# A change to a kernel

A Trainium2 kernel in raw Bass. Each change is traced through the code before it is run; then its result is given, and at the end why.

## The inputs

The reference program's inputs, by name, type and shape:

~~~text
L0_attn_resid: float32 [4, 512, 512]
L0_attn_Wq: float32 [512, 512]
L0_attn_Wk: float32 [512, 128]
L0_attn_Wv: float32 [512, 128]
L0_attn_Wo: float32 [512, 512]
L0_ffn_W_gate: float32 [1376, 512]
L0_ffn_W_up: float32 [1376, 512]
L0_ffn_W_down: float32 [512, 1376]
~~~

## The kernel

This version passes the check below. Parts that the changes do not touch are left out, as marked.

~~~python
from contextlib import ExitStack
import concourse.bass as bass
from concourse import mybir
F32 = mybir.dt.float32
F32R = mybir.dt.float32r
BF16 = mybir.dt.bfloat16
AXIS = mybir.AxisListType
ALU = mybir.AluOpType
ACT = mybir.ActivationFunctionType
P = 128
B, T, D = 4, 512, 512
NKV, GROUP, DH = 8, 4, 16
F = 1376
TT, KC = T // P, D // P
QT = D // P
KVW = NKV * DH
FT = -(-F // P)
FW = [min(P, F - P * f) for f in range(FT)]
FIRST = (D + 2 * KVW) // (2 * P)
SCALE = float(DH) ** -0.5
EPS = 1e-5
MASKED = -1.0e30
LOWEST = -3.0e38
CHUNK_N = [T - P * c for c in range(TT)]
CHUNK_AT = [sum(CHUNK_N[:c]) for c in range(TT + 1)]
HEADS_OF = [T // n for n in CHUNK_N]
# ... lines 27 to 35 stand in the diff
ROWS_M = ROWS + 2
RING = 6
DMA = 16
N_ROPE = 1 + QT
HALF = DH // 2
PAIR_HEADS = P // HALF
PV_AT = {(1, 1): (-1, (2, 3)), (3, 3): (0, (0, 1))}
# ... lines 43 to 46 left out
def pieces_at(units):
    at, done = {}, {}
    for place, (kind, k, first) in enumerate(units):
        steps = [gap(first + n) for n in range(1 if kind in "TU" else 4)]
        for piece in range(4):
            at.setdefault(steps[min(piece, len(steps) - 1)], []).append((place, kind, k, piece))
        done[steps[-1]] = (place, kind, k)
    return at, done
QKV_UNITS = [("R", 0, 0), ("R", 1, 5), ("R", 2, 10), ("R", 3, 15), ("R", 4, 20), ("V", 0, 25), ("U", 0, 30)]
NEXT_T = [("T", 0, 32), ("T", 1, 34), ("T", 2, 36), ("T", 3, 38)]
LAST_UNITS = [("W", 0, 10), ("W", 1, 15), ("W", 2, 20), ("W", 3, 25), ("T", 0, 33), ("T", 1, 35), ("T", 2, 37),
# ... lines 58 to 66 stand in the diff
REST_STEP = (3, PAIR_AT[0] + 4, PAIR_AT[0] + 7, PAIR_AT[1] + 4, PAIR_AT[1] + 7)
PRE_REST = (3, 6, 8)
PRE_STEPS = PAIR_STEPS
LO_SLOT = {7: 0, 14: 1, 15: 2, 22: 3, 25: 4}
NEXT_XT = {26: 0, 27: 1, 29: 2, 31: 3}
LAST_XT = {26: 0, 28: 1, 29: 2, 30: 3}
LAST_O = {26: 5, 30: 6}
# ... lines 74 to 79 left out
                19: [(1, 3)]}
O_LOAD = {9: [(2, 0)], 10: [(2, 1)], 11: [(2, 2), (2, 3)], 13: [(3, 0)], 14: [(3, 1)], 15: [(3, 2), (3, 3)]}
W_DONE = 10
STATS_AFTER, MEAN_AFTER, NORMAL_AFTER = 1, 2, 3
FFN_LOAD, FFN_HI, FFN_LO = (2, 3, 6, 7), 19, 25
def masked_by_max(n, heads):
# ... lines 86 to 99 stand in the diff
    def __init__(self, nc, ctx):
        def sb(name, shape, dt=F32):
            return ctx.enter_context(nc.sbuf_tensor(name, shape, dt))
        def sem(name):
            return ctx.enter_context(nc.semaphore(name))
        sb("front", [P, 96])
        self.wo = [sb(f"wo_{p}", [P, KC, D], F32R) for p in ("hi", "lo")]
# ... lines 107 to 134 left out
def load_o_chunk(sp, d, to, b, t, c):
    o = d["o"][b].rearrange("g (j s w) t -> s (g j) w t", j=GROUP, s=2)[0]
    heads, at = slice(P // DH * c, P // DH * (c + 1)), slice(P * t, P * (t + 1))
    sp.dma_start(to.o_in[:, t % 2, c], o[heads, :, at]).then_inc(to.o_loaded[t % 2], DMA)
    sp.dma_start(to.inverse[:, t % 2, c], d["inverse"][b, heads, at].unsqueeze(1).broadcast_to(
# ... lines 140 to 146 left out
def ctx_high(act, to, b, t, parts):
    act.wait_ge(to.ctx_scaled, TT * b + t + 1)
    act.copy(parts[0][:], to.o_in[:, t % 2]).then_inc(to.ctx_hi_ready, 1)
# ... lines 150 to 168 left out
def row_sums(d, b):
    return d["o"][b].rearrange("g (j s w) (k t) -> s w (g j) k t", j=GROUP, s=2, k=TT)[1, 0]
def row_inverses(d, b):
    return d["inverse"][b].rearrange("h (k t) -> (h k) t", k=TT)
def phase_1(nc, d, to):
    with ExitStack() as ctx:
        def sb(name, shape, dt=F32):
            return ctx.enter_context(nc.sbuf_tensor(name, shape, dt))
        def psum(name, shape):
            return ctx.enter_context(nc.psum_tensor(name, shape, F32))
        def sem(name):
            return ctx.enter_context(nc.semaphore(name))
        ident = to.ident
        mask_q = sb("mask_q", [P, GROUP, P], BF16)
# ... lines 183 to 196 left out
        v_next = sb("v_next", [P, TT, KVW])
        v_ones = sb("v_ones", [P, TT, NKV, 2 * DH])
        q_rows = [sb(f"q_rows{r}", [ROWS_M, GROUP, T], BF16) for r in range(RING)]
        k_rows = [sb(f"k_rows{r}", [ROWS_M, T], BF16) for r in range(RING)]
        probs = sb("probs", [P, 2, GROUP, CHUNK_AT[TT]])
        o_sb = sb("o_sb", [P, 2, T])
# ... lines 203 to 210 stand in the diff
        rstd = sb("rstd", [P, TT])
        carrier = sb("carrier", [P, 2, TT])
        w_raw = probs[:].rearrange("p r j t -> p (r j t)")[:, 0:KC * (D + 2 * KVW)].rearrange("p (c n) -> p c n", c=KC)
        ps_s = psum("ps_s", [P, S_BANKS, T])
        ps_t = psum("ps_t", [P, S_BANKS, T])
        ps_o = psum("ps_o", [P, T])
        ps_d = psum("ps_d", [P, T])
        def dense_bank(unit):
            if isinstance(unit, int) and unit < PRE_DENSE and unit % PRE_BANKS:
                return ps_t[:, unit % PRE_BANKS - 1]
            return ps_d[:]
# ... lines 222 to 235 left out
        dense_ready = sem("dense_ready")
        dense_evacuated = sem("dense_evacuated")
# ... lines 238 to 241 left out
        r_top_ready = sem("r_top_ready")
        r_lo_ready = sem("r_lo_ready")
        r_stored = [sem(f"r_stored{k}") for k in range(N_ROPE)]
        v_ready = sem("v_ready")
        rows_staged = [sem(f"rows_staged{r}") for r in range(RING)]
        scores_ready = sem("scores_ready")
# ... lines 248 to 253 stand in the diff
        probs_masked = sem("probs_masked")
        pv_done = sem("pv_done")
        o_evacuated = sem("o_evacuated")
        wo_loaded = sem("wo_loaded")
        wo_hi_ready = sem("wo_hi_ready")
        wo_split = sem("wo_split")
# ... lines 260 to 265 left out
        LAST_UNIT0 = UNIT0[B - 1]
        R_STORE = (2 * PARTS * DMA,) + (PARTS * DMA,) * QT
        ROW_DMAS = 2 * PARTS * DMA
        def o_tile(b, g):
            if isinstance(b, int) and b == B - 1 and g == NKV - 1:
# ... lines 271 to 276 left out
        def r_unit(b, k):
            return UNIT0[b - 1] + k if b else KC + k
# ... lines 279 to 299 left out
        def _(sp):
# ... lines 301 to 304 left out
            for at, name, width in ((D, "wk", KVW), (0, "wq", D), (D + KVW, "wv", KVW)):
                sp.dma_start(w_raw[:, :, at:at + width],
                             d[name].rearrange("(c p) n -> p c n", p=P)).then_inc(w_loaded[name], DMA)
            sp.dma_start(cos[:], d["cos"]).then_inc(tables_loaded, DMA)
            sp.dma_start(sin[:], d["sin"]).then_inc(tables_loaded, DMA)
            sp.dma_start(d["wo_raw"], d["wo"]).then_inc(raw_copied, DMA)
            def copy_raw(n):
                name = ("wg", "wu", "wd")[n // 4]
                rows = d[name].shape[0] // 4
                at = slice(rows * (n % 4), rows * (n % 4 + 1))
# ... lines 315 to 321 stand in the diff
                    sp.wait_ge(r_stored[1 + g // 2], R_STORE[1] * (b + 1))
                    sp.wait_ge(r_stored[2 + g // 2], R_STORE[1] * (b + 1))
                r = n % RING
                heads = d["q_parts"][b, GROUP * g:GROUP * (g + 1)]
                at = 0
                for part in range(PARTS):
                    times = PARTS - part
                    rows = slice(at, at + DH * times)
                    if "k" in tiles:
                        sp.dma_start(k_rows[r][rows], d["k_parts"][b, g, part].unsqueeze(0).broadcast_to(
                            [times, DH, T])).then_inc(rows_staged[r], DMA)
                    if "q" in tiles:
                        sp.dma_start(q_rows[r][rows], heads[:, 0:times].rearrange("j p w t -> (p w) j t")
# ... lines 335 to 345 stand in the diff
                to_dram = d["o"][b, g] if g >= 0 else d["o"][b - 1, NKV - 1]
                sp.dma_start(to_dram, o_tile(b, g)).then_inc(to.last_o_stored if last else o_stored[g % 2], DMA)
            def load_sums(b):
                for stored in o_stored:
                    sp.wait_ge(stored, DMA * NKV // 2 * (b + 1))
                sp.dma_start(sums[:], row_sums(d, b)).then_inc(sums_loaded, DMA)
# ... lines 352 to 366 left out
            def prepare_batch_0(slot):
                if slot in FFN_LOAD:
                    c = FFN_LOAD.index(slot)
                    if c == 0:
                        sp.wait_ge(dense_ready, LAST_UNIT0)
                    for at, name in ((0, "wg_raw"), (FIRST * P, "wu_raw")):
                        sp.dma_start(w_lo[:, c, at:at + FIRST * P].bitcast(F32),
# ... lines 374 to 378 left out
                if slot == W_DONE + 1 + TT * t and 0 <= t < TT - 2:
                    sp.wait_ge(dense_evacuated, w_unit(t) + 1)
                    load_residual(sp, d, to, 0, t + 2)
            def iteration(b, has_next):
                for slot in range(TT * NKV):
                    g, i = slot // TT, slot % TT
                    n = NKV * b + g
# ... lines 386 to 393 left out
                    if i == 0 and n + 3 < GROUPS:
                        stage_rows((n + 3) // NKV, (n + 3) % NKV, n + 3)
                    if i == 1 and n + 1 < GROUPS:
# ... lines 397 to 409 left out
                if not has_next:
                    store_o(b, NKV - 1)
            sp.wait_ge(rows_cleared, RING)
# ... lines 413 to 424 left out
            for r, stored in enumerate(o_stored):
                sp.wait_ge(stored, DMA * (NKV // 2 * B - r))
            for k, stored in enumerate(r_stored):
# ... lines 428 to 430 left out
        def _(pool):
# ... lines 432 to 435 left out
            pool.memset(ident_b[:], 0.0)
# ... lines 437 to 439 left out
            for tile in (ident, ident_b):
# ... lines 441 to 445 left out
            nc.gpsimd.affine_select(out=mask_q[:], in_=mask_q[:], compare_op=ALU.is_ge, fill=MASKED, base=0,
                                    pattern=[[0, GROUP], [-1, P]], channel_multiplier=1).then_inc(consts_ready, 1)
            pool.wait_ge(consts_ready, 1)
            def layernorm_scale(b, tiles=slice(0, TT)):
# ... lines 450 to 467 left out
            def rotate_keys(b, s):
                r = rot[:, 0, 0]
                if s == 0:
                    rot_free(b, 0)
                    pool.wait_ge(dense_evacuated, r_unit(b, 0) + 1)
# ... lines 473 to 479 left out
            def rotate_pair(b, pair, s):
                k, at = 1 + 2 * pair, PAIR_AT[pair]
                first, second = rot[:, k % 2, 0], rot[:, (k + 1) % 2, 0]
                if s == 0:
                    rot_free(b, k)
                    pool.wait_ge(dense_evacuated, r_unit(b, k) + 1)
                    rope_op(b, at, first, raw[:, 0], cos[:], ALU.mult)
                elif s == 1:
                    rot_free(b, k + 1)
                    rope_op(b, at + 1, second, raw[:, 0], sin[:], ALU.mult)
                elif s == 2:
                    pool.wait_ge(dense_evacuated, r_unit(b, k + 1) + 1)
                    rope_op(b, at + 2, turned[:], raw[:, 1], sin[:], ALU.mult)
                elif s == 3:
                    rope_op(b, at + 3, first, first, turned[:], ALU.subtract)
                elif s == 4:
                    rest_op(b, at + 4, k)
                elif s == 5:
                    rope_op(b, at + 5, turned[:], raw[:, 1], cos[:], ALU.mult)
                elif s == 6:
                    rope_op(b, at + 6, second, second, turned[:], ALU.add)
                else:
                    rest_op(b, at + 7, k + 1)
# ... lines 503 to 507 left out
            layernorm_scale(0, slice(0, 2))
            pool.wait_ge(rstd_ready, 1)
            layernorm_scale(0, slice(2, 4))
            pool.wait_ge(rstd_ready, 2)
            for r in range(RING // 2, RING):
                pool.memset(k_rows[r][ROWS:ROWS_M], -1.0).then_inc(rows_cleared, 1)
            pool.wait_ge(rows_cleared, RING)
            pool.wait_ge(tables_loaded, 2 * DMA)
            layernorm_scale(1)
            pool.wait_ge(xn_ready, TT * 2)
            for s in range(KEY_STEPS + PAIR_STEPS, KEY_STEPS + 2 * PAIR_STEPS):
# ... lines 519 to 525 stand in the diff
                                        pattern=[[0, GROUP], [1, P]], channel_multiplier=-1).then_inc(probs_masked, 1)
            def iteration(b, has_next):
                for slot in range(TT * NKV):
                    if b + 2 < B and slot == MEAN_SLOT + 1:
                        layernorm_scale(b + 2)
                    t = (slot - W_DONE - MEAN_AFTER) // TT
                    if not has_next and slot == W_DONE + MEAN_AFTER + TT * t and 0 <= t < TT:
# ... lines 533 to 535 left out
                    if has_next:
                        for s, at in enumerate(ROPE_SLOT):
                            if at == slot:
# ... lines 539 to 543 left out
        def _(act):
            def xt_high(unit, kc):
                act.wait_ge(dense_ready, unit + 1)
                nc.scalar.copy(xt_hi[:, kc], dense_bank(unit)).then_inc(xt_hi_ready, 1)
            def keys_turned(unit):
                act.wait_ge(dense_ready, unit + 1)
                nc.scalar.mul(raw[0:P // 2, 1], dense_bank(unit)[P // 2:P], -1.0).then_inc(turned_ready, 1)
                nc.scalar.copy(raw[P // 2:P, 1], dense_bank(unit)[0:P // 2]).then_inc(turned_ready, 1)
            def raw_rows(b, k, unit):
# ... lines 553 to 559 left out
                act.wait_ge(dense_ready, unit + 1)
                act.wait_ge(dense_evacuated, unit)
                nc.scalar.copy(raw[:, max(k - 1, 0) % 2], dense_bank(unit)).then_inc(dense_evacuated, 1)
            def rotated_top(b, k):
# ... lines 564 to 569 left out
                nc.scalar.copy(r_top[:, r], rot[:, r].bitcast(BF16).rearrange("p w (t two) -> p w t two", two=2)[:, :, :, 1]
                               ).then_inc(r_top_ready, 1)
            def v_features(unit):
                act.wait_ge(dense_ready, unit + 1)
                act.wait_ge(dense_evacuated, unit)
                nc.scalar.copy(v_t[:], dense_bank(unit)).then_inc(dense_evacuated, 1)
            def v_evacuate(unit):
                act.wait_ge(dense_ready, unit + 1)
                act.wait_ge(dense_evacuated, unit)
                nc.scalar.copy(v_next[:].rearrange("p t n -> p (t n)"), dense_bank(unit)).then_inc(dense_evacuated, 1)
            def v_place(b, unit):
                act.wait_ge(dense_evacuated, unit + 1)
                nc.scalar.copy(v_ones[:, :, :, 0:DH].rearrange("p t h w -> p (t h) w"),
                               v_next[:].rearrange("p t (h w) -> p (t h) w", w=DH)).then_inc(v_ready, 1)
            def max_high(n):
# ... lines 585 to 608 stand in the diff
                if positive(NKV // 2 * b + g // 2):
                    act.wait_ge(o_stored[g % 2], DMA * (NKV // 2 * b + g // 2))
                nc.scalar.copy(o_tile(b, g), ps_o[:]).then_inc(o_evacuated, 1)
            def first_ctx_high(t):
                if t >= 2:
                    act.wait_ge(dense_ready, w_unit(t - 2) + 1)
                ctx_high(act, to, 0, t, first_ctx(t))
            def dense_read(b, place, kind, k):
                unit = UNIT0[b] + place
# ... lines 618 to 620 left out
                    raw_rows(b + 1, k, unit)
                elif kind == "V":
                    v_features(unit)
                elif kind == "U":
                    v_evacuate(unit)
            def iteration(b, has_next):
                done = pieces_at(UNITS_IN[b])[1]
# ... lines 628 to 635 stand in the diff
                            v_place(b, UNIT0[b - 1] + 6 if b else KC + N_ROPE + 1)
                    for u in range(GROUP // HEADS_OF[i]):
                        exponential(b, g, i, u)
                        if i == 0 and u == 0 and n + 1 < GROUPS:
                            max_high(n + 1)
                        for j in range(HEADS_OF[i] * u, HEADS_OF[i] * (u + 1)):
                            if (slot, j) in done:
# ... lines 643 to 647 left out
                    if not has_next and WO_HI <= slot < WO_HI + KC:
                        c = slot - WO_HI
                        act.wait_ge(wo_loaded, KC * DMA)
                        nc.scalar.copy(to.wo[0][:, c], to.wo[1][:, c].bitcast(F32)).then_inc(wo_hi_ready, 1)
                    if not has_next and FFN_HI <= slot < FFN_HI + KC:
                        c = slot - FFN_HI
                        act.wait_ge(ffn_loaded, 2 * KC * DMA)
                        nc.scalar.copy(w_hi[:, c], w_lo[:, c].bitcast(F32)).then_inc(ffn_hi_ready, 1)
            act.wait_ge(w_loaded["wk"], DMA)
            nc.scalar.copy(w_hi[:, :, D:D + KVW], w_raw[:, :, D:D + KVW]).then_inc(w_hi_ready, 1)
# ... lines 658 to 660 left out
            for c in range(KC):
                nc.scalar.copy(w_hi[:, c, 0:D], w_raw[:, c, 0:D]).then_inc(w_hi_ready, 1)
            act.wait_ge(w_loaded["wv"], DMA)
            nc.scalar.copy(w_hi[:, :, D + KVW:], w_raw[:, :, D + KVW:]).then_inc(w_hi_ready, 1)
# ... lines 665 to 672 left out
            v_evacuate(KC + N_ROPE + 1)
            act.wait_ge(consts_ready, 1)
            v_place(0, KC + N_ROPE + 1)
            for kc in range(KC):
                xt_high(KC + N_ROPE + 2 + kc, kc)
            rotated_top(0, 3)
# ... lines 679 to 685 stand in the diff
        @block.vector
        def _(dve):
            swap = [(p + DH // 2) % DH + DH * (p // DH) for p in range(32)]
            def layernorm_stats(b, t):
                dve.wait_ge(x_loaded[t], DMA * (b + 1))
                nc.vector.bn_stats(stats[:, t], x_in[:, t]).then_inc(ln_stats, 1)
# ... lines 692 to 699 left out
            def xt_low(b, kc, unit):
                dve.wait_ge(xt_hi_ready, KC * b + kc + 1)
                nc.vector.tensor_tensor(xt_lo[:, kc], dense_bank(unit), xt_hi[:, kc].bitcast(F32),
                                        ALU.subtract).then_inc(dense_evacuated, 1)
            def rotated_low(b, k):
                r = k % 2
                rest_done(dve, b, k)
                if k >= 2:
                    dve.wait_ge(r_stored[k - 2], R_STORE[k - 2] * (b + 1))
                elif b:
                    dve.wait_ge(r_stored[N_ROPE - 1 - k], R_STORE[1] * b)
                nc.vector.tensor_tensor(r_low[:, r], rot[:, r, 1], top_bits(rot[:, r, 1]), ALU.subtract
                                        ).then_inc(r_lo_ready, 1)
            def row_max(n, g, i, between=()):
# ... lines 714 to 721 stand in the diff
                                                       accum_out=m_raw[:, g % 2, at:at + 1]).then_inc(max_done, 1)
                    else:
                        nc.vector.tensor_reduce(out=m_raw[:, g % 2, at:at + heads], op=ALU.max, axis=AXIS.X,
                                                in_=bank.rearrange("p (j t) -> p j t", j=heads)).then_inc(max_done, 1)
                    if u < len(between):
                        between[u]()
            def max_low(n):
# ... lines 729 to 734 stand in the diff
                    dve.wait_ge(inverse_stored, DMA * b)
                nc.vector.reciprocal(sums[:], sums[:]).then_inc(inverse_ready, 1)
            def split_wo(c):
                dve.wait_ge(wo_hi_ready, c + 1)
                nc.vector.tensor_tensor(to.wo[1][:, c], to.wo[1][:, c].bitcast(F32), to.wo[0][:, c].bitcast(F32),
                                        ALU.subtract).then_inc(wo_split, 1)
# ... lines 741 to 743 left out
            def first_residual(t):
                dve.wait_ge(dense_ready, w_unit(t) + 1)
                add_residual(dve, to, 0, t, ps_d[:], x_in).then_inc(dense_evacuated, 1)
            def first_statistics(t):
                dve.wait_ge(dense_evacuated, w_unit(t) + 1)
# ... lines 749 to 754 left out
            def last_xt(kc):
                unit = LAST_UNIT0 + TT + kc
                dve.wait_ge(dense_ready, unit + 1)
                nc.vector.tensor_copy(xt_hi[:, kc], dense_bank(unit)).then_inc(xt_hi_ready, 1)
                xt_low(B, kc, unit)
            def last_output(g):
                dve.wait_ge(pv_done, NKV * (B - 1) + g + 1)
                if g < NKV - 1:
                    dve.wait_ge(o_stored[g % 2], DMA * (NKV // 2 * (B - 1) + g // 2))
                nc.vector.tensor_copy(o_tile(B - 1, g), ps_o[:]).then_inc(o_evacuated, 1)
            def next_work(b, slot):
                work = []
                if slot in LO_SLOT:
                    work.append(lambda: rotated_low(b + 1, LO_SLOT[slot]))
                if b + 2 < B:
# ... lines 770 to 775 left out
                    if slot in NEXT_XT:
                        work.append(lambda: xt_low(b + 2, NEXT_XT[slot], UNIT0[b] + len(QKV_UNITS) + NEXT_XT[slot]))
# ... lines 778 to 796 left out
            def iteration(b, has_next):
                for slot in range(TT * NKV):
                    g, i = slot // TT, slot % TT
                    n = NKV * b + g
                    others = next_work(b, slot) if has_next else batch_0_work(slot)
                    if positive(b) and slot == INVERSE_SLOT:
# ... lines 803 to 808 stand in the diff
                    for work in others:
                        work()
            def split_w(n, lo, raw, hi):
                dve.wait_ge(w_hi_ready, n)
                nc.vector.tensor_tensor(lo, raw, hi.bitcast(F32), ALU.subtract).then_inc(w_split, 1)
            def first_keys():
                dve.wait_ge(turned_ready, 2)
                nc.vector.tensor_tensor(rot[:, 0, 0], dense_bank(KC), cos[:], ALU.mult).then_inc(dense_evacuated, 1)
# ... lines 817 to 823 left out
            def first_pair():
                first, second, a, b = rot[:, 1, 0], rot[:, 0, 0], dense_bank(KC + 1), dense_bank(KC + 2)
                dve.wait_ge(dense_ready, KC + 2)
# ... lines 827 to 829 left out
                dve.wait_ge(dense_ready, KC + 3)
# ... lines 831 to 834 left out
                dve.wait_ge(r_lo_ready, 1)
                nc.vector.tensor_tensor(second, a, sin[:], ALU.mult).then_inc(dense_evacuated, 1)
                first_rest(1)
                nc.vector.tensor_tensor(turned[:], b, cos[:], ALU.mult).then_inc(dense_evacuated, 1)
                rotated_low(0, 1)
                dve.wait_ge(dense_evacuated, KC + 3)
# ... lines 841 to 847 stand in the diff
                for t in tiles:
                    layernorm_stats(0, t)
                layernorm_mean(0, tiles)
            for t in range(TT):
                layernorm_apply(0, t)
            split_w(1, w_lo[:, :, D:D + KVW], w_raw[:, :, D:D + KVW], w_hi[:, :, D:D + KVW])
            for kc in range(KC):
# ... lines 855 to 860 left out
            rotated_low(0, 0)
# ... lines 862 to 864 left out
            layernorm_mean(1)
            for t in range(TT):
                layernorm_apply(1, t)
            for kc in range(KC):
                xt_low(1, kc, KC + N_ROPE + 2 + kc)
            row_max(0, 0, 0)
# ... lines 871 to 877 stand in the diff
                iteration(b, b < B - 1)
            last_output(NKV - 1)
        @block.tensor
        def _(pe):
            PRODUCTS = ((0, 0), (0, 1), (1, 0))
            W, X = (w_hi, w_lo), (xt_hi, xt_lo)
            def bank_free(unit, piece):
                read = unit - PRE_BANKS + 1 if isinstance(unit, int) and unit < PRE_DENSE else unit
                if piece == 0 and positive(read):
                    pe.wait_ge(dense_evacuated, read)
            def transposed_x(b, kc, unit, t):
                if t == 0:
                    pe.wait_ge(xn_ready, TT * (b + 1))
                bank_free(unit, t)
                mm = nc.tensor.transpose(dense_bank(unit)[:, P * t:P * (t + 1)], xn[:, t, P * kc:P * (kc + 1)], ident[:])
                if t == TT - 1:
                    mm.then_inc(dense_ready, 1)
            def project(kind, k, unit, c):
                at = D + KVW if kind == "V" else D if k == 0 else P * (k - 1)
                if kind == "R" and k == 0 and (c == 0 or unit == KC):
                    pe.wait_ge(dense_evacuated, c + 1 if unit == KC else unit)
                bank_free(unit, c)
                for n, (w, x) in enumerate(PRODUCTS):
                    mm = nc.tensor.matmul(dense_bank(unit), W[w][:, c, at:at + P], X[x][:, c, :], start=(c == 0 and n == 0),
                                          stop=(c == KC - 1 and n == 2))
                if c == KC - 1:
                    mm.then_inc(dense_ready, 1)
            def transposed_v(unit, t):
                if t == 0:
                    pe.wait_ge(dense_evacuated, unit)
                bank_free(unit, t)
                mm = nc.tensor.transpose(dense_bank(unit)[:, KVW * t:KVW * (t + 1)], v_t[:, P * t:P * (t + 1)],
                                         ident[0:KVW, 0:KVW])
                if t == TT - 1:
                    mm.then_inc(dense_ready, 1)
            def first_out(t, unit, c):
# ... lines 914 to 916 left out
                bank_free(unit, c)
                for n, (x, w) in enumerate(PRODUCTS):
                    mm = nc.tensor.matmul(ps_d[:], first_ctx(t)[x][:, c, :], to.wo[w][:, c, :],
                                          start=(c == 0 and n == 0), stop=(c == KC - 1 and n == 2))
                if c == KC - 1:
                    mm.then_inc(dense_ready, 1)
# ... lines 923 to 929 left out
                else:
                    project(kind, k, unit, piece)
            def scores(b, g, i, j):
                n = NKV * b + g
                r, q = n % RING, TT - 1 - i
                heads, width = HEADS_OF[i], CHUNK_N[i]
# ... lines 936 to 945 stand in the diff
                    mm.then_inc(scores_ready, 1)
# ... lines 947 to 962 stand in the diff
                heads, width = HEADS_OF[c], CHUNK_N[c]
# ... lines 964 to 975 stand in the diff
                n = NKV * b + g
                pe.wait_ge(probs_masked, TT * n + c + 1)
                if c == 0:
                    if positive(n):
                        pe.wait_ge(o_evacuated, n)
                    if g == 0:
                        pe.wait_ge(v_ready, b + 1)
                for j in range(GROUP):
                    mm = nc.tensor.matmul(ps_o[32 * j:32 * j + 2 * DH, P * c:T], v_ones[:, c, g % NKV, :],
# ... lines 985 to 988 left out
            def iteration(b, has_next):
                pieces = pieces_at(UNITS_IN[b])[0]
                for slot in range(TT * NKV):
                    g, i = slot // TT, slot % TT
                    n = NKV * b + g
                    for j in range(GROUP):
                        scores_t(b, g, i, j)
                        if n + 2 < GROUPS:
                            scores((n + 2) // NKV, (n + 2) % NKV, i, j)
                        if (i, j) in PV_AT:
                            after, chunks = PV_AT[i, j]
                            for c in chunks if n + after >= 0 else ():
# ... lines 1001 to 1008 stand in the diff
            pe.wait_ge(consts_ready, 1)
            split_for = {KC: 1, KC + 1: KC + 1, KC + N_ROPE: KC + 2}
            for t in range(TT):
                pe.wait_ge(xn_ready, t + 1)
                for kc in range(KC):
                    mm = nc.tensor.transpose(dense_bank(kc)[:, P * t:P * (t + 1)], xn[:, t, P * kc:P * (kc + 1)], ident[:])
                    if t == TT - 1:
                        mm.then_inc(dense_ready, 1)
            for unit in range(KC, PRE_DENSE):
                kind, k, of = ("R", unit - KC, 0) if unit < KC + N_ROPE else (
                    "V", 0, 0) if unit == KC + N_ROPE else ("U", 0, 0) if unit == KC + N_ROPE + 1 else (
                    "T", unit - KC - N_ROPE - 2, 1)
                if unit in split_for:
                    pe.wait_ge(w_split, split_for[unit])
                for piece in range(4):
                    dense(of, kind, k, unit, piece)
            for n in range(2):
# ... lines 1026 to 1033 stand in the diff
def ring_units(has_next):
    units = []
    for f in range(FT):
        units += [("gate", f), ("up", f)]
        if has_next and 0 <= f - WO_SLOT < TT:
            units.append(("wo", f - WO_SLOT))
    if has_next:
        units += [("T", kc) for kc in range(KC)]
    return {u: n for n, u in enumerate(units)}
BANKS = 4
# ... lines 1044 to 1046 left out
def phase_2(nc, d, to):
    with ExitStack() as ctx:
        def sb(name, shape, dt=F32):
            return ctx.enter_context(nc.sbuf_tensor(name, shape, dt))
        def sem(name):
            return ctx.enter_context(nc.semaphore(name))
# ... lines 1053 to 1060 left out
        bank = [ctx.enter_context(nc.psum_tensor(f"bank{k}", [P, T], F32)) for k in range(BANKS)]
# ... lines 1062 to 1085 left out
        def ffn_tile(w, f):
            at = KC * P * (f - FIRST)
            return w[:, at:at + KC * FW[f]].rearrange("p (c n) -> p c n", c=KC)
# ... lines 1089 to 1162 left out
        def _(act):
            def split_ffn_hi(f):
                act.wait_ge(ffn_loaded[f], DMA * (splits(f + 1) - splits(f)))
                m = FW[f]
                for w in (wg, wu) if f >= FIRST else ():
                    nc.scalar.copy(ffn_tile(w[0], f), ffn_tile(w[1], f).bitcast(F32)).then_inc(ffn_hi_ready, 1)
                nc.scalar.copy(wd[0][0:m, f], wd[1][0:m, f].bitcast(F32)).then_inc(ffn_hi_ready, 1)
# ... lines 1170 to 1174 left out
            def xt_hi(b, kc, units):
                act.wait_ge(xt_done, KC * (b - 1) + kc + 1)
                nc.scalar.copy(xt[0][:, kc], bank[units["T", kc] % BANKS][:]).then_inc(xt_hi_ready, 1)
            def iteration(b, has_next):
                units = RING_FULL if has_next else RING_LAST
                first = isinstance(b, int) and b == 0
                for f in range(FT):
# ... lines 1182 to 1185 left out
                    nc.scalar.activation(h[0:m, r], bank[units["gate", f] % BANKS][0:m, :], ACT.Silu
# ... lines 1187 to 1190 left out
                    nc.scalar.copy(h_parts[0][0:m, r], h[0:m, r]).then_inc(h_hi_ready, 1)
# ... lines 1192 to 1205 left out
        def _(dve):
            def split_ffn_lo(f):
                m = FW[f]
                for k, w in enumerate((wg, wu) if f >= FIRST else ()):
# ... lines 1210 to 1215 left out
            def residual(b, t, units):
                n = TT * (b - 1) + t
                dve.wait_ge(wo_done, n + 1)
                add_residual(dve, to, b, t, bank[units["wo", t] % BANKS][:], xn).then_inc(x1_ready, 1)
# ... lines 1220 to 1224 left out
            def xt_lo(b, kc, units):
                k = units["T", kc] % BANKS
                dve.wait_ge(xt_hi_ready, KC * (b - 1) + kc + 1)
                nc.vector.tensor_tensor(xt[1][:, kc], bank[k][:], xt[0][:, kc].bitcast(F32),
                                        ALU.subtract).then_inc(xt_ready, 1)
            def iteration(b, has_next):
                units = RING_FULL if has_next else RING_LAST
                first = isinstance(b, int) and b == 0
                for f in range(FT):
# ... lines 1234 to 1240 left out
                    nc.vector.tensor_tensor(h[0:m, r], h[0:m, r], bank[units["up", f] % BANKS][0:m, :],
# ... lines 1242 to 1275 left out
        def _(pe):
            PRODUCTS = ((0, 0), (0, 1), (1, 0))
            def three_products(out, weights, moving, chunks):
                for c in range(chunks):
                    for n, (w, m) in enumerate(PRODUCTS):
# ... lines 1281 to 1300 left out
            def project_out(b, t, units, at):
                unit = units["wo", t]
                pe.wait_ge(to.ctx_lo_ready, TT * b + t + 1)
                wait_bank(unit, units, at)
                three_products(bank[unit % BANKS][:], lambda w, c: ctx_t[w][:, c, :], lambda m, c: wo[m][:, c, :],
                               KC).then_inc(wo_done, 1)
            def transposed_x(b, kc, units, at):
                unit = units["T", kc]
                pe.wait_ge(xn_ready, TT * b)
                wait_bank(unit, units, at)
                for t in range(TT):
                    mm = nc.tensor.transpose(bank[unit % BANKS][:, P * t:P * (t + 1)],
                                             xn[:, t, P * kc:P * (kc + 1)], to.ident[:])
                mm.then_inc(xt_done, 1)
            def down(b, f):
# ... lines 1316 to 1321 left out
                for t in range(TT):
                    for k, (w, p) in enumerate(PRODUCTS):
# ... lines 1324 to 1327 left out
            def iteration(b, has_next):
# ... lines 1329 to 1332 left out
                for f in range(FT):
# ... lines 1334 to 1336 left out
                    for name, weights, ready in (("gate", gate_weights, gate_ready), ("up", up_weights, up_ready)):
                        unit = units[name, f]
                        wait_bank(unit, units, b)
                        three_products(bank[unit % BANKS][0:m, :], lambda q, c: weights(q, c, f),
                                       lambda q, c: xt[q][:, c, :], KC).then_inc(ready, 1)
# ... lines 1342 to 1358 left out
def rope_tables():
# ... lines 1360 to 1362 left out
    at = np.arange(0, DH, 2, dtype=f) / f(DH)
    freq = f(1.0 / (2.0 * np.pi)) * np.power(f(theta), -at)
# ... lines 1365 to 1371 left out
    heads = P // HALF
    return np.tile(cos, (heads, 1)).astype(f), np.tile(sin, (heads, 1)).astype(f)
def kernel(L0_attn_resid, L0_attn_Wq, L0_attn_Wk, L0_attn_Wv, L0_attn_Wo, L0_ffn_W_gate, L0_ffn_W_up,
# ... lines 1375 to 1381 left out
    wk = np.asarray(L0_attn_Wk).reshape(D, NKV, 2, HALF).transpose(0, 2, 1, 3).reshape(D, KVW)
# ... lines 1383 to 1390 left out
    for name, shape in (("q_parts", (B, D // DH, PARTS, DH, T)), ("k_parts", (B, NKV, PARTS, DH, T))):
        d[name] = nc.dram_tensor(f"scratch_{name}", shape, BF16, kind="Internal").ap()
    for name, shape in (("o", (B, NKV, P, T)), ("inverse", (B, NKV * GROUP, T)), ("x1", (B, T, D)),
# ... lines 1394 to 1399 left out
~~~

## The check

Each version is built for the chip and then run in the instruction-level simulator with its race detector on. The run must end, and the outputs must be finite and agree with the reference within bounds. A version can fail by a data race, a semaphore race, a deadlock, NaN or inf, wrong values, a read of memory that it has not written, or a refusal by the build. The simulator fills memory that was never written with NaN and refuses most reads of bytes that still belong to an earlier tile.

## Change 1, to the kernel above

~~~diff
--- before.py
+++ after.py
@@ -27,9 +27,8 @@
 BANK_AT = [sum(GROUP // h for h in HEADS_OF[:i]) for i in range(TT + 1)]
 BANKS_OF = BANK_AT[TT]
 S_BANKS = 3
-MAX_POS = BANK_AT[1]
-T_AT = [at + (c > 0) for c, at in enumerate(BANK_AT)]
-T_BANKS_OF = BANKS_OF + 1
+BLOCK = 32
+BLOCKS = P // BLOCK
 GROUPS = B * NKV
 PARTS = 3
 ROWS = DH * PARTS * (PARTS + 1) // 2
@@ -58,9 +57,8 @@
               ("T", 3, 39)]
 UNITS_IN = [QKV_UNITS + NEXT_T] * (B - 2) + [QKV_UNITS, LAST_UNITS]
 PRE_DENSE = KC + N_ROPE + 2 + KC
-PRE_UNITS = PRE_DENSE + 1
 PRE_BANKS = 1 + S_BANKS
-UNIT0 = [PRE_UNITS + sum(len(u) for u in UNITS_IN[:b]) for b in range(B)]
+UNIT0 = [PRE_DENSE + sum(len(u) for u in UNITS_IN[:b]) for b in range(B)]
 ROPE_SLOT = [3, 4, 5, 6, 7, 8, 11, 11, 12, 12, 13, 14, 16, 17, 19, 20, 21, 22, 23, 24]
 KEY_STEPS, PAIR_STEPS = 4, 8
 PAIR_AT = (KEY_STEPS, KEY_STEPS + PAIR_STEPS)
@@ -86,14 +84,12 @@
     return heads == 1 and n >= 2
 def positive(count):
     return not isinstance(count, int) or count > 0
-def last_in_bank(k):
-    if k >= S_BANKS:
-        return k - S_BANKS
-    return max(n for n in range(BANKS_OF) if n % S_BANKS == k) - BANKS_OF
+def s_place(n, i, u):
+    return BANKS_OF * n + BANK_AT[i] + u
 def t_count(n, pos):
-    return T_BANKS_OF * n + pos + 1 - (n == GROUPS - 1 and pos >= MAX_POS)
+    return BANKS_OF * n + pos + 1
 def t_before(n, pos):
-    return t_count(n, pos - S_BANKS) if pos >= S_BANKS else t_count(n - 1, pos + T_BANKS_OF - S_BANKS) if n else 0
+    return max(t_count(n, pos) - S_BANKS, 0)
 def rope_step(b, s):
     return PRE_STEPS + (KEY_STEPS + 2 * PAIR_STEPS) * (b - 1) + s + 1
 class Handover:
@@ -203,8 +199,8 @@
         sums = sb("sums", [P, P])
         ident_b = sb("ident_b", [P, P], BF16)
         m_raw = sb("m_raw", [P, 2, TT * GROUP])
-        m_parts = sb("m_parts", [P, 2, P // (GROUP * TT), GROUP, TT], BF16)
-        m_t = [sb(f"m_t{r}", [2 * GROUP * TT, P], BF16) for r in range(2)]
+        m_parts = sb("m_parts", [P, 2, 2, GROUP, TT], BF16)
+        m_t = [sb(f"m_t{r}", [P, BLOCK], BF16) for r in range(2)]
         stats = sb("stats", [P, TT, 6])
         mean_var = sb("mean_var", [P, TT, 2])
         var_eps = sb("var_eps", [P, TT])
@@ -248,6 +244,7 @@
         max_done = sem("max_done")
         m_hi_ready = sem("m_hi_ready")
         m_split = sem("m_split")
+        max_turned = sem("max_turned")
         m_staged = [sem(f"m_staged{r}") for r in range(2)]
         scores_t_ready = sem("scores_t_ready")
         exp_done = sem("exp_done")
@@ -315,7 +312,7 @@
                 sp.dma_start(d[name + "_raw"][at], d[name][at]).then_inc(raw_copied, DMA)
             def stage_rows(b, g, n, tiles=("k", "q")):
                 if n >= RING:
-                    sp.wait_ge(scores_t_ready, t_count(n - RING, T_BANKS_OF - 1))
+                    sp.wait_ge(scores_t_ready, t_count(n - RING, BANKS_OF - 1))
                 if "k" in tiles and g == 0:
                     sp.wait_ge(r_stored[0], R_STORE[0] * (b + 1))
                 if "q" in tiles and g % 4 == 0:
@@ -335,11 +332,10 @@
                                      ).then_inc(rows_staged[r], DMA)
                     at += DH * times
             def stage_max(n):
-                if n == 0:
-                    sp.wait_ge(dense_evacuated, PRE_UNITS)
-                else:
-                    sp.wait_ge(exp_done, t_count(n - 1, MAX_POS))
-                sp.dma_start(q_rows[n % RING][ROWS:ROWS_M], m_t[n % 2][:]).then_inc(m_staged[n % 2], DMA)
+                sp.wait_ge(max_turned, n + 1)
+                rows = q_rows[n % RING][ROWS:ROWS_M].rearrange("w j (q k t) -> w (j q) k t", q=TT, k=BLOCKS)
+                for k in range(BLOCKS):
+                    sp.dma_start(rows[:, :, k], m_t[n % 2][BLOCK * k:BLOCK * (k + 1)]).then_inc(m_staged[n % 2], DMA)
             def store_o(b, g):
                 sp.wait_ge(o_evacuated, NKV * b + g + 1)
                 last = isinstance(b, int) and b == B - 1 and g == NKV - 1
@@ -519,7 +515,7 @@
                 rotate(0, s)
             def mask_probs(b, g, c):
                 n = NKV * b + g
-                pool.wait_ge(exp_done, t_count(n, T_AT[c] + GROUP // HEADS_OF[c] - 1))
+                pool.wait_ge(exp_done, t_count(n, BANK_AT[c] + GROUP // HEADS_OF[c] - 1))
                 nc.gpsimd.tensor_tensor(carrier[:, g % 2, c:c + 1], half[:, 0:1], half[:, 0:1], ALU.add)
                 diagonal = probs[:, g % 2, :, CHUNK_AT[c]:CHUNK_AT[c] + P]
                 nc.gpsimd.affine_select(out=diagonal, in_=diagonal, compare_op=ALU.is_ge, fill=0.0, base=0,
@@ -585,24 +581,14 @@
                 act.wait_ge(max_done, BANKS_OF * (n + 1))
                 nc.scalar.copy(m_parts[:, n % 2, 0], m_raw[:, n % 2, :].rearrange("p (q j) -> p j q", j=GROUP)
                                ).then_inc(m_hi_ready, 1)
-            def max_evacuate(n):
-                rows = slice(0, 2 * GROUP * TT)
-                if n >= 2:
-                    act.wait_ge(m_staged[n % 2], DMA * (n // 2))
-                if n == 0:
-                    act.wait_ge(dense_ready, PRE_UNITS)
-                    nc.scalar.copy(m_t[0][:], ps_d[rows, 0:P]).then_inc(dense_evacuated, 1)
-                else:
-                    act.wait_ge(scores_t_ready, t_count(n - 1, MAX_POS))
-                    nc.scalar.copy(m_t[n % 2][:], ps_t[rows, MAX_POS % S_BANKS, 0:P]).then_inc(exp_done, 1)
             def exponential(b, g, c, u):
-                heads, n, pos = HEADS_OF[c], NKV * b + g, T_AT[c] + u
+                heads, n, pos = HEADS_OF[c], NKV * b + g, BANK_AT[c] + u
                 if c == 0 and u == 0 and n >= 2:
                     act.wait_ge(pv_done, n - 1)
                 act.wait_ge(scores_t_ready, t_count(n, pos))
                 nc.scalar.activation(
                     probs[:, g % 2, heads * u:heads * (u + 1), CHUNK_AT[c]:CHUNK_AT[c + 1]],
-                    ps_t[:, pos % S_BANKS, 0:heads * CHUNK_N[c]].rearrange("p (j t) -> p j t", j=heads),
+                    ps_t[:, (BANKS_OF * n + pos) % S_BANKS, 0:heads * CHUNK_N[c]].rearrange("p (j t) -> p j t", j=heads),
                     ACT.Exp, scale=SCALE).then_inc(exp_done, 1)
             def o_evacuate(b, g):
                 act.wait_ge(pv_done, NKV * b + g + 1)
@@ -628,8 +614,6 @@
                 for slot in range(TT * NKV):
                     g, i = slot // TT, slot % TT
                     n = NKV * b + g
-                    if i == 1 and n + 1 < GROUPS:
-                        max_evacuate(n + 1)
                     if i == PV_EVACUATE and n >= 1 and (has_next or slot not in LAST_O):
                         o_evacuate(b, g - 1)
                         if g == 0:
@@ -679,7 +663,6 @@
             store_rotated(act, 0, 3)
             rotated_top(0, 4)
             max_high(0)
-            max_evacuate(0)
             store_rotated(act, 0, 4)
             for b in range(B):
                 iteration(b, b < B - 1)
@@ -714,8 +697,8 @@
                 heads, width = HEADS_OF[i], CHUNK_N[i]
                 for u in range(GROUP // heads):
                     at = GROUP * (TT - 1 - i) + heads * u
-                    dve.wait_ge(scores_ready, BANKS_OF * n + BANK_AT[i] + u + 1)
-                    bank = ps_s[:, (BANK_AT[i] + u) % S_BANKS, 0:heads * width]
+                    dve.wait_ge(scores_ready, s_place(n, i, u) + 1)
+                    bank = ps_s[:, s_place(n, i, u) % S_BANKS, 0:heads * width]
                     if masked_by_max(n, heads):
                         nc.vector.tensor_tensor_reduce(out=bank, in0=bank, in1=mask_row[:, T - width:T], scale=1.0,
                                                        scalar=LOWEST, op0=ALU.add, op1=ALU.max,
@@ -729,6 +712,12 @@
                 dve.wait_ge(m_hi_ready, n + 1)
                 nc.vector.tensor_tensor(m_parts[:, n % 2, 1], m_raw[:, n % 2, :].rearrange("p (q j) -> p j q", j=GROUP),
                                         m_parts[:, n % 2, 0], ALU.subtract).then_inc(m_split, 1)
+            def turn_max(n):
+                dve.wait_ge(m_split, n + 1)
+                if n >= 2:
+                    dve.wait_ge(m_staged[n % 2], BLOCKS * DMA * (n // 2))
+                nc.vector.transpose(m_t[n % 2][:], m_parts[:, n % 2].rearrange("p w j q -> p (w j q)")
+                                    ).then_inc(max_turned, 1)
             def invert_sums(b):
                 dve.wait_ge(sums_loaded, DMA * (b + 1))
                 if positive(b):
@@ -803,6 +792,8 @@
                         others.append(lambda: invert_sums(b - 1))
                     if i == 0 and n + 1 < GROUPS:
                         others[0:0] = [lambda: None, lambda: max_low(n + 1)]
+                    if i == 1 and n + 1 < GROUPS:
+                        others.insert(0, lambda: turn_max(n + 1))
                     if n + 2 < GROUPS:
                         row_max(n + 2, g, i, others)
                         others = others[GROUP // HEADS_OF[i]:]
@@ -841,7 +832,6 @@
                 nc.vector.tensor_tensor(second, second, turned[:], ALU.add).then_inc(pre_rope, 1)
                 first_rest(2)
                 rotated_low(0, 2)
-            nc.vector.memset(m_parts[:, :, 2:], 0.0)
             for r in range(RING // 2):
                 nc.vector.memset(k_rows[r][ROWS:ROWS_M], -1.0).then_inc(rows_cleared, 1)
             for tiles in ((0, 1), (2, 3)):
@@ -871,7 +861,7 @@
             row_max(0, 0, 1, [lambda: None, lambda: rotated_low(0, 3)])
             row_max(0, 0, 2)
             row_max(0, 0, 3)
-            row_max(1, 1, 0, [lambda: max_low(0), lambda: None, lambda: rotated_low(0, 4)])
+            row_max(1, 1, 0, [lambda: max_low(0), lambda: turn_max(0), lambda: rotated_low(0, 4)])
             for i in range(1, TT):
                 row_max(1, 1, i)
             for b in range(B):
@@ -936,10 +926,10 @@
                 u, place = j // heads, j % heads
                 if i == 0 and j == 0:
                     pe.wait_ge(rows_staged[r], ROW_DMAS * (n // RING + 1))
-                before = BANKS_OF * n + last_in_bank(BANK_AT[i] + u) + 1
+                before = s_place(n, i, u) - S_BANKS + 1
                 if place == 0 and positive(before):
                     pe.wait_ge(max_done, before)
-                bank = ps_s[:, (BANK_AT[i] + u) % S_BANKS, 0:heads * width].rearrange("p (j t) -> p j t", j=heads)
+                bank = ps_s[:, s_place(n, i, u) % S_BANKS, 0:heads * width].rearrange("p (j t) -> p j t", j=heads)
                 mm = nc.tensor.matmul(bank[:, place], q_rows[r][0:ROWS, j, P * q:P * (q + 1)], k_rows[r][0:ROWS, 0:width],
                                       start=(place == 0), stop=masked_by_max(n, heads))
                 if masked_by_max(n, heads):
@@ -947,16 +937,6 @@
                 elif place == heads - 1:
                     nc.tensor.matmul(bank[:, :, P * q:width], ident_b[:], mask_q[:, 0:heads, :], start=False, stop=True
                                      ).then_inc(scores_ready, 1)
-            def transposed_max(n):
-                pe.wait_ge(m_split, n + 1)
-                if n == 0:
-                    bank_free(PRE_UNITS - 1, 0)
-                    to, ready = ps_d[:], dense_ready
-                else:
-                    pe.wait_ge(exp_done, t_before(n - 1, MAX_POS))
-                    to, ready = ps_t[:, MAX_POS % S_BANKS], scores_t_ready
-                nc.tensor.matmul(to[:, 0:P], m_parts[:, n % 2].rearrange("p w j q -> p (w j q)"),
-                                 ident_b[:], start=True, stop=True).then_inc(ready, 1)
             def scores_t(b, g, c, j):
                 n = NKV * b + g
                 r = n % RING
@@ -964,12 +944,14 @@
                 if (j + 1) % heads:
                     return
                 u = j // heads
-                pos = T_AT[c] + u
+                pos = BANK_AT[c] + u
+                if n == 0 and c == 0 and j == 0:
+                    pe.wait_ge(dense_evacuated, PRE_DENSE)
                 if c == 0 and j == 0:
-                    pe.wait_ge(m_staged[n % 2], DMA * (n // 2 + 1))
+                    pe.wait_ge(m_staged[n % 2], BLOCKS * DMA * (n // 2 + 1))
                 if t_before(n, pos):
                     pe.wait_ge(exp_done, t_before(n, pos))
-                nc.tensor.matmul(ps_t[:, pos % S_BANKS, 0:heads * width],
+                nc.tensor.matmul(ps_t[:, (BANKS_OF * n + pos) % S_BANKS, 0:heads * width],
                                  k_rows[r][:, P * c:P * (c + 1)], q_rows[r][:, heads * u:heads * (u + 1), P * c:T],
                                  start=True, stop=True).then_inc(scores_t_ready, 1)
             def weighted_v(b, g, c):
@@ -1001,8 +983,6 @@
                                 weighted_v(b, g + after, c)
                         for place, kind, k, piece in pieces.get((slot, j), ()):
                             dense(b + 2 if has_next and kind == "T" else b + 1, kind, k, UNIT0[b] + place, piece)
-                        if (i, j) == (0, GROUP - 1) and n + 1 < GROUPS:
-                            transposed_max(n + 1)
                 if not has_next:
                     for c in (2, 3):
                         weighted_v(b, NKV - 1, c)
@@ -1026,8 +1006,6 @@
                 for i in range(TT):
                     for j in range(GROUP):
                         scores(0, n, i, j)
-                    if (n, i) == (1, 0):
-                        transposed_max(0)
             for b in range(B):
                 iteration(b, b < B - 1)
 WO_SLOT = 3
~~~

### Trace

1. The diff, hunk by hunk.
 - Constants: `MAX_POS`, `T_AT`, `T_BANKS_OF` go; `BLOCK = 32`, `BLOCKS = 4` come.
 - `PRE_UNITS` goes; `UNIT0` starts at `PRE_DENSE`.
 - `last_in_bank` becomes `s_place`; `t_count` and `t_before` run over `BANKS_OF`.
 - `m_parts` shrinks to [P, 2, 2, GROUP, TT]; each `m_t` becomes [P, 32], BF16.
 - New semaphore `max_turned`.
 - `stage_rows` and `mask_probs` follow the new counts; `stage_max` issues four DMAs.
 - ACT loses `max_evacuate`; DVE gains `turn_max`; PE loses `transposed_max`.
 - `row_max`, `scores`, `scores_t` and `exponential` rotate banks by global place.
 - The memset of `m_parts[:, :, 2:]` goes.

2. Numbers. CHUNK_N = [512, 384, 256, 128], so HEADS_OF = [1, 1, 2, 4]. Banks per chunk are 4, 4, 2, 1, so BANK_AT = [0, 4, 8, 10, 11] and BANKS_OF = 11. GROUPS = 32, ROWS = 16·6 = 96, ROWS_M = 98. KC = 4, N_ROPE = 5, PRE_DENSE = 4+5+2+4 = 15, PRE_BANKS = 4.

3. Do score banks rotate consistently? `s_place(n, i, u)` = 11n + BANK_AT[i] + u, bank = that mod 3. The reuse wait is `max_done >= place - 2`, meaning place − 3 has been reduced. Place 0: count −2, no wait; place 3: waits for 1; place 11 (n=1): waits for 9, hence place 8, bank 2 = 11 mod 3. The DVE increments `max_done` once per place in order: `row_max(0,..)`, then `row_max(1,1,..)`, then n+2 in the iterations. PE issues the same order. This closes by `before`.

4. Do transposed-score banks rotate consistently? `t_count(n,pos)` = 11n+pos+1; `t_before` = that − 3. For place p it waits for `exp_done >= p-2`, so place p−3 is read. `exponential` increments once per place, and `max_evacuate`, the other incrementer, is gone. The last place is 351, count 352; no special case remains. `mask_probs` waits for the last bank of chunk c: c=3 gives pos 10, count 11n+11. Both ring arithmetic and bank index use 11n+pos.

5. Who frees `ps_t` before group 0? `dense_bank` uses ps_t for units under 15 with unit % 4 nonzero; units 12, 13 and 14 give ps_d, bank 0 and bank 1, while unit 11 used bank 2. The added `pe.wait_ge(dense_evacuated, PRE_DENSE)` stands under c == 0 and j == 0; with heads = 1 at c = 0 the early return `(j + 1) % heads` is 0, so it runs. Units number 15, each with an evacuation: `xt_low(1, kc, ...)` gives the last four. Previously the sixteenth came from `max_evacuate(0)`. UNIT0[0] is now 15, and the later `dense_evacuated, unit` waits follow it. For unit 15, `bank_free` takes read = 15, all earlier evacuated. This closes.

6. Is the turn correct? `m_parts[:, n % 2]` has 2·4·4 = 32 columns per partition, bf16. `nc.vector.transpose` to [128, 32]: the Trainium skill's VectorE page says the DVE transposes independent 32×32 blocks. Block k: m_t[32k + a, c] = m_parts[32k + c, a], a = w·16 + j·4 + q. Output partition 32k+a holds, for a = (w j q), the 32 tokens 32k..32k+31 of tile q. Both operands are SBUF, bf16, equal dtypes, 128 partitions.

7. Does the staging put them in the right places? Destination `q_rows[...][96:98]` is [2, 4, 512]. The rearrange "w j (q k t) -> w (j q) k t" with q=4, k=4 makes t=32. Grouping (j q) is legal: j step 512, q step 128, 512 = 4·128. `rows[:, :, k]` is [2, 16, 32]: row w, head j, tile q, tokens 128q + 32k + t. Source `m_t[32k:32k+32]` is [32, 32], partition a = w·16 + (j q). Element order agrees: a runs over w, then j, then q.
 The shapes differ: [2, 16, 32] against [32, 32]. The previous code paired [2, 4, 512] with [32, 128], also unequal shapes with equal element order, 4096 each; here 1024 each. The last dims there were 512 against 128, so the DMA builder took a mismatch of split. The new destination has inner runs of 32 contiguous, 64 bytes, and strides 128. Dim 0 alone steps partitions on both sides, as the SBUF page demands. Nothing printed rejects it; descriptors are 32 per DMA, far under limits.

8. Semaphore of staging. Each group adds 4·16 = 64 to `m_staged[n % 2]`. `scores_t` waits for 64·(n//2+1), the full sum for all groups of that parity. Can group n+2's pieces fill in for group n's? `turn_max(n+2)` waits `m_staged >= 64·(n//2+1)` before writing, and `stage_max(n+2)` waits `max_turned >= n+3`. So no n+2 DMA starts until n's have landed. This closes. Four DMAs share one semaphore, yet only the total is awaited.

9. Does `stage_max` overwrite q_rows still read? q_rows[n % 6] rows 96:98 were last read by `scores_t` of group n−6. Formerly the `exp_done` wait on n−1 covered it. Now `max_turned >= n+1` is what remains. Is n−6 finished by then? `max_turned` n+1 follows `m_split`, from `max_high(n)`, which waits `max_done >= 11(n+1)`; those follow `scores(n)`, which waits `rows_staged[r]`, whose DMAs were issued after SP waited on `scores_t_ready >= t_count(n-6, 10)` = all of n−6. Also SP itself executed that wait in its own order. Closed.

10. Is `m_parts` guarded? `max_high(n)` on ACT writes slot n % 2 part 0 after `max_done`; the old reader, PE's matmul of n−2, is now the DVE's `turn_max(n-2)`. `max_done >= 11(n+1)` includes DVE increments issued after `turn_max(n-2)`. Placement: `turn_max(n+1)` is in slot i=1 of group n; the `row_max(n+2, g, i)` there continues after it. For `max_high(m)`, m = n+1, waiting on the last reduction of group m, issued in iteration m−2, slot i=3; `turn_max(m-2)` ran in iteration m−3. Engine FIFO starts them in order, but is completion of `turn_max` implied? The VectorE page says the next op does not start until the pipe empties, but denies that as a visibility fence for read-after-write. Here it is a read finishing before a much later instruction's increment, with dozens of DVE ops between. Beyond that, `scores_t(m-2)` needs `m_staged`, and `exponential(m-1, 0, 0)` precedes `max_high(m)` on ACT: its `scores_t_ready` count follows `m_staged` of m−1 and, earlier on PE, of m−2, which follows `max_turned`. Ordered by semaphores. `max_low(m)` follows `m_hi_ready`.

11. Is `m_raw` read safely? `row_max(n+2)` writes slot n % 2 in iteration n; readers `max_high(n)`, `max_low(n)` occurred in iteration n−1, and `max_low` waited on `m_hi_ready`. Its own completion was covered by `m_split`, which `turn_max(n)` now waits for on the DVE itself. For group 2: `max_low(0)` and `turn_max(0)` precede. Good.

12. Does the new DVE wait deadlock? Prologue: `row_max(1, 1, 0, [max_low(0), turn_max(0), ...])`. `max_low(0)` needs `max_high(0)` on ACT, which comes after `rotated_top(0, 4)` and `store_rotated(0, 3)`; the DVE's `rotated_low(0, 3)` ran earlier and `rotated_low(0, 4)` later. These placements predate the change. `max_high(0)` precedes `store_rotated(act, 0, 4)`, which awaits r_lo 4, issued after it. `turn_max(0)` only needs `m_split` 1. PE: `scores(0,1)` need `max_done` for places to 11+, which advance from `row_max`; the first call `between[0]` runs after u=0, and PE needs nothing of `turn_max` there.
 In iterations: slot i=1 of n, `others.insert(0, turn_max(n+1))`, after slot i=0's `max_low(n+1)` at u=1. `m_staged` for n−1 was awaited by PE for group n−1 already, and staged by SP in the iteration before. SP: `stage_max(n+1)` at i == 1 follows `stage_rows(n+3)` at i == 0, which waits on `scores_t_ready` of n−3; met. PE group n+1 needs it; DVE does not need PE group n+1 for it. `max_high(n+1)` on ACT occurs after the exponential of place 0 of group n, which needs PE's first `scores_t(n)`. For `max_high(n+1)`, `row_max(n+1)` ended in iteration n−1. No cycle.

13. The removed memset leaves `m_parts[:, :, 2:]` with no existence. Are all 32 columns written? Part 0 by `max_high` (4×4), part 1 by `max_low`. m_raw column order (q j): at = 4(3−i)+head, all 16 written. `k_rows` rows 96:98 of −1 remain set. The product of −1 with hi and lo subtracts the max, as before.

14. The late-binding check: `others.insert(0, lambda: turn_max(n + 1))` is used within the same slot. For n+2 ≥ 32 the loop runs `for work in others`. At n=30, `turn_max(31)` still runs there; order `max_low(31)` in slot 0 first. In n=31 no turn. The `between` list at i=1 has 4 banks, so the call occurs after u=0. Is `others` shorter in i=1 slots a problem? The slice drops the first four, all called.

15. Forecast. The riskiest new access is the four-DMA write of `q_rows` from `m_t`, whose readers are closed by `BLOCKS * DMA * (n // 2 + 1)` and whose writer is closed by `max_turned`. Its unequal shapes and the omitted lines leave residual doubt. No fault was found on any printed line, so a pass is expected.

Verdict before the run: it passes the check (chance of passing: 77 in 100).

### Result

The version passed the check. It also gave the right result on a Trainium2 chip.

## Why change 1 passed

A near version failed with a data race:

~~~text
PsumBankConflict: PSUM bank conflict (core 0): PE WRITE(ps_t) and the earlier Activation READ(ps_t) both use PSUM bank 3, partitions 0-31, and nothing orders them: the earlier instruction is Activation instruction #50 and engine PE is only synchronized with Activation instructions through #46.
Prior Instruction I-1482 : ACT Activation wait:S[scores_t_ready]>=10 out=[dt.float32@probs_set+3456:[[10240, 128], [1280, 2], [1, 256]]] in=[dt.float32@ps_t_set:[[1536, 128], [1, 512]], 0, 0.25, 0] func=ActivationFunctionType.Exp  update:S[exp_done]++1
[cut]
~~~

From that version to this one (the hunks that bear on the fault; 2 others are left out):

~~~diff
--- before.py
+++ after.py
@@ -85,12 +85,10 @@
 def positive(count):
     return not isinstance(count, int) or count > 0
-def last_in_bank(k):
-    if k >= S_BANKS:
-        return k - S_BANKS
-    return max(n for n in range(BANKS_OF) if n % S_BANKS == k) - BANKS_OF
+def s_place(n, i, u):
+    return BANKS_OF * n + BANK_AT[i] + u
 def t_count(n, pos):
     return BANKS_OF * n + pos + 1
 def t_before(n, pos):
-    return t_count(n, pos - S_BANKS) if pos >= S_BANKS else t_count(n - 1, pos + BANKS_OF - S_BANKS) if n else 0
+    return max(t_count(n, pos) - S_BANKS, 0)
 def rope_step(b, s):
     return PRE_STEPS + (KEY_STEPS + 2 * PAIR_STEPS) * (b - 1) + s + 1
@@ -591,5 +589,5 @@
                 nc.scalar.activation(
                     probs[:, g % 2, heads * u:heads * (u + 1), CHUNK_AT[c]:CHUNK_AT[c + 1]],
-                    ps_t[:, pos % S_BANKS, 0:heads * CHUNK_N[c]].rearrange("p (j t) -> p j t", j=heads),
+                    ps_t[:, (BANKS_OF * n + pos) % S_BANKS, 0:heads * CHUNK_N[c]].rearrange("p (j t) -> p j t", j=heads),
                     ACT.Exp, scale=SCALE).then_inc(exp_done, 1)
             def o_evacuate(b, g):
@@ -948,9 +946,11 @@
                 u = j // heads
                 pos = BANK_AT[c] + u
+                if n == 0 and c == 0 and j == 0:
+                    pe.wait_ge(dense_evacuated, PRE_DENSE)
                 if c == 0 and j == 0:
                     pe.wait_ge(m_staged[n % 2], BLOCKS * DMA * (n // 2 + 1))
                 if t_before(n, pos):
                     pe.wait_ge(exp_done, t_before(n, pos))
-                nc.tensor.matmul(ps_t[:, pos % S_BANKS, 0:heads * width],
+                nc.tensor.matmul(ps_t[:, (BANKS_OF * n + pos) % S_BANKS, 0:heads * width],
                                  k_rows[r][:, P * c:P * (c + 1)], q_rows[r][:, heads * u:heads * (u + 1), P * c:T],
                                  start=True, stop=True).then_inc(scores_t_ready, 1)
~~~

The weak place is reuse of the three `ps_t` banks across groups. `BANKS_OF` is 11, no multiple of `S_BANKS`, so bank choice and reuse wait must count alike. Here place p = 11n + pos takes bank `(BANKS_OF * n + pos) % S_BANKS`, and `max(t_count(n, pos) - S_BANKS, 0)` makes PE wait for `exp_done` >= p − 2, the read of place p − 3 in that same bank.

The near version chose `pos % S_BANKS` but at pos below 3 waited for `t_count(n - 1, pos + BANKS_OF - S_BANKS)`. For pos 0 that is place 8 of the group before, bank 2, whereas bank 0 was last read at place 9.

The message fits. Its reader waits for `scores_t_ready` >= 10, which is place 9, at `ps_t` offset 0. Its output offset 3456 = 2·1280 + 896 is chunk 2, second half. The unordered PE write is likely group 1, pos 0, which waits only for `exp_done` >= 9. By the same count pos 1 waits for place 9 while bank 1 was read at place 10.

The rule comes from the message and the PSUM page: two engines on one bank and quadrant must be ordered. `ps_s` was safe there, because `last_in_bank` found the true last user.

The trace in hindsight. The forecast was right. Step 4 decided it: `t_before` waits for place p − 3 and `exponential` and `scores_t` share the index 11n + pos; step 5 closes the first use of `ps_t` with `dense_evacuated`.

Step 10 overstates with "dozens of DVE ops between": the printed lines give 6 + 11 = 17 reductions, the awaited one included, plus one `max_low` and one `turn_max`, 19, apart from the other work in `others`, which is partly left out. Its semaphore chain carries the conclusion.

Step 7 rested on a guess that the DMA builder accepts [2, 16, 32] against [32, 32]; the result settles that. Step 12 relied on left-out lines for `stage_max` at i == 1 and for `store_rotated`; the run met no deadlock.

To carry over. When a bank ring runs on across groups whose bank count is not a multiple of the ring size, check at the first places of a group that the bank index and the reuse wait name the same earlier user.
